# A change to a kernel

A Trainium2 kernel in raw Bass. Each change is traced through the code before it is run; then its result is given, and at the end why.

## The inputs

From the reference program:

~~~python
kernel_name = 'mk_conv_preact_d4_conv_nchw8_r4_adc212'
~~~

The reference program's inputs, by name, type and shape:

~~~text
x: float32 [2, 8, 256, 256]
L0_conv_w1: float32 [8, 256, 1024]
L0_conv_b1: float32 [8, 1024]
L0_conv_w2: float32 [8, 1024, 256]
L0_conv_b2: float32 [8, 256]
L1_conv_weight: float32 [8, 8, 3, 3]
L1_conv_bias: float32 [8]
L2_conv_w1: float32 [8, 256, 1024]
L2_conv_b1: float32 [8, 1024]
L2_conv_w2: float32 [8, 1024, 256]
L2_conv_b2: float32 [8, 256]
L3_conv_w1: float32 [8, 256, 1024]
L3_conv_b1: float32 [8, 1024]
L3_conv_w2: float32 [8, 1024, 256]
L3_conv_b2: float32 [8, 256]
~~~

## The kernel

This version passes the check below. Parts that the changes do not touch are left out, as marked.

~~~python
from contextlib import ExitStack
import concourse.bass as bass
import concourse.mybir as mybir
F32 = mybir.dt.float32
F32R = mybir.dt.float32r
ALU = mybir.AluOpType
ACT = mybir.ActivationFunctionType
AX = mybir.AxisListType
B, C, N, D, H = 2, 8, 256, 256, 1024
PART = 128
DC = D // PART
NC = N // PART
TOK = B * N
HT = H // PART
NPAIR = C // 2
LAYERS = 3
BCOLS = C * HT + C * DC
GN_EPS = 1e-5
RING = 4
KS = 3
ROWS = PART // C
OUTR = ROWS - (KS - 1)
NBLK = -(-D // OUTR)
LASTROW = D + 2 - ROWS
NP = N + 2
DP = D + 2
TILES = -(-NBLK // 2)
CRING = 3
GROUPS = [(-(-PART // OUTR), 6), (16, 9), (NBLK, TILES - 1)]
STORED = [end for end, tile in GROUPS]
# ... lines 31 to 45 left out
HALVED = (C - 1, C, C + 1)
CROSSED = (C, C + 1)
def units(E):
    return 2 * HT if isinstance(E, int) and E in HALVED else HT
def order(P):
    if isinstance(P, int) and 2 * P in CROSSED:
        return [(ee, b * HT + t) for b in range(B) for ee in range(2) for t in range(HT)]
    return [(ee, t) for ee in range(2) for t in range(units(2 * P + ee if isinstance(P, int) else None))]
def slots(E, layer=None):
    return HT * (E + sum(E > h for h in HALVED)) if isinstance(E, int) else (
        HT * E + (len(HALVED) * HT if layer else 0))
def slot_of(E, t, layer=None):
    if isinstance(E, int) and E in CROSSED:
        return slots(C) + (t // HT * 2 + E - C) * HT + t % HT
    return slots(E, layer) + t
def norm_of(E, b):
    return 2 * C + 2 * b + E - C if isinstance(E, int) and E in CROSSED else 2 * E + b
def evicts(E, layer=None):
    return DC * (E + sum(E > h for h in HALVED)) if isinstance(E, int) else (
        DC * E + (len(HALVED) * DC if layer else 0))
def evicts_for(E, b, layer):
    if not isinstance(E, int):
        return evicts(E - 1, layer)
    if E == C - 1:
        return evicts(E) if b else evicts(E - 1)
    if E in CROSSED:
        return evicts(C) + (2 * b + E - C - 1) * DC if b or E > C else evicts(C)
    return evicts(E) - DC if E == C + 2 else evicts(E - 1)
ONE_BATCH = {7: 0, 8: 1, 9: 0, 10: 1}
def batches(J):
    return (ONE_BATCH[J],) if isinstance(J, int) and J in ONE_BATCH else tuple(range(B))
def jobs_weighed(J, late):
    return B * J - sum(J > j for j in ONE_BATCH) if isinstance(J, int) else B * J - (len(ONE_BATCH) if late else 0)
USUAL = dict(sums=0, aggregate=1, mean=3, deviate=3, variance=5, eps=6, scale=7)
def jobs_of(P, ee, f):
    if not isinstance(P, int):
        if f == 0:
            return [(2 * P + ee, USUAL, 2 * P - 2 if ee else 2 * P + 2, P - 1 if ee else NPAIR)]
        return [] if ee else [(P + 7, USUAL, 2 * (P - NPAIR * f) + 2, NPAIR)]
    E = 2 * P + ee
    if E == 0:
        return [(1, dict(sums=4, aggregate=5, mean=6, deviate=6, variance=7), 2, NPAIR)]
    if E == 1:
        return [(1, dict(eps=0, scale=1), 2, NPAIR)]
    if E == 7:
        return [(6, USUAL, 4, 2),
                (7, dict(sums=10, aggregate=11, mean=12, deviate=12, variance=13, eps=13, scale=14), 6, 3)]
    if E == C:
        return [(11, dict(mean=8, deviate=8, variance=10, eps=10, scale=12), 2, NPAIR)]
    if E == C + 1:
        return [(10, dict(sums=0, aggregate=0, mean=2, deviate=2, variance=3, eps=4, scale=4), 0, NPAIR),
                (11, dict(sums=6, aggregate=7), 2, NPAIR)]
    if P >= 5 and ee == 0 and P + 1 < LAYERS * NPAIR:
        return [(P + 7, USUAL, (2 * P + 2) % C, NPAIR)]
    return []
def job_for(P, f):
    if isinstance(P, int):
        return {0: 0, 1: 1, 2: 2, 3: 4, 4: 10}.get(P, P + 6)
    return P if f == 0 else P + 6
def known(value):
    return value if isinstance(value, int) else -1
def norms_of(P, ee, f):
    E = 2 * P + ee
    if isinstance(P, int) and E in HALVED:
        return {C - 1: {}, C: {4: (C + 1, 0, 9), 10: (C + 1, 1, 10), 13: (C + 2, 0, 11)},
                C + 1: {5: (C, 1, 10), 9: (C + 2, 1, 11)}}[E]
    if isinstance(P, int) and E == LAYERS * C - 1:
        return {}
    if ee and f == 0 and not isinstance(P, int):
        J = 2 * P
    else:
        J = job_for(P + 1 if ee else P, f)
    return {2: (E + 1, 0, J), 4: (E + 1, 1, J)}
def split_at(P, ee, t):
    E = 2 * P + ee
    if isinstance(P, int):
        if E == LAYERS * C - 1:
            return None
        if E == C:
            return t + 4 if t < 4 else None
        if E == C + 1:
            return t - HT if t >= HT else None
    return t if t < HT else None
def build(nc, x, w1, b1, w2, b2, cw, cb, out):
    x1_dram = nc.dram_tensor("x1_scratch", (C, DP, TOK), F32, kind="Internal").ap()
    x2_dram = nc.dram_tensor("x2_scratch", (B, NBLK, ROWS, C, N), F32, kind="Internal").ap()
    with ExitStack() as ctx:
        def sb(name, shape, dt=F32, where=ctx):
            return where.enter_context(nc.sbuf_tensor(name, shape, dt))
        def bank(name):
            return ctx.enter_context(nc.psum_tensor(name, [PART, 512], F32))
        def sem(name):
            return ctx.enter_context(nc.semaphore(name))
        XT = sb("XT", [PART, DC, B, C, N])
# ... lines 140 to 145 left out
        XN = sb("XN", [PART, B, DC, N])
# ... lines 147 to 153 left out
        BT = sb("BT", [PART, LAYERS * BCOLS])
        BN = sb("BN", [PART, B, 2, 6])
        MV = sb("MV", [PART, B, 2])
        MEAN = sb("MEAN", [PART, B])
        DM = sb("DM", [PART, B])
        Q = sb("Q", [PART, B])
        VE = sb("VE", [PART, B])
        RS = sb("RS", [PART, B])
        ST = sb("ST", [PART, NPAIR + 1, 2 * B])
        CST = sb("CST", [PART, 2 * B])
        conv_rep = sb("conv_rep", [PART, C, KS * KS])
        conv_out = sb("conv_out", [PART, C * KS * KS])
        member = sb("member", [PART, NPAIR, 2, ROWS])
        group = sb("group", [PART, NPAIR])
        of_group = sb("of_group", [PART, NPAIR, 2])
        conv_bias = sb("conv_bias", [PART, 1])
        conv_mean = sb("conv_mean", [PART, 1])
        conv_abs = sb("conv_abs", [PART, C * KS * KS])
        conv_sum = sb("conv_sum", [PART, 1])
        conv_neg = sb("conv_neg", [PART, C, KS * KS])
        conv_sign = sb("conv_sign", [PART, C, KS * KS])
        diag = sb("diag", [PART, KS, C, ROWS])
        mask = sb("mask", [PART, KS, ROWS])
        band_tap = sb("band_tap", [PART, KS, ROWS, C])
        band_sum = sb("band_sum", [PART, ROWS, C])
        BAND = sb("BAND", [PART, KS, ROWS, C], F32R)
        CN = sb("CN", [PART, 2, 2, NP])
        with ExitStack() as use:
            NAT = sb("NAT", [PART, NPAIR, B, 2, NC, D], F32, use)
        with ExitStack() as use:
            XFIN = sb("XFIN", [PART, 2, DC, B, N], F32, use)
            OUTT = sb("OUTT", [PART, B, NC, D], F32, use)
        XC = sb("XC", [PART, B, NBLK, NP])
        HR = sb("HR", [PART, 2, TOK])
# ... lines 188 to 193 left out
        ACC = [[bank(f"ACC_{i}_{m}") for m in range(DC)] for i in range(2)]
        STAT = bank("STAT")
        TR = bank("TR")
        ROT = [ACC[1][0], ACC[1][1], ACC[0][0], ACC[0][1]]
        x_in = [sem(f"x_in{g}") for g in range(NPAIR)]
        w1_in, w2_in, bias_in, conv_in = sem("w1_in"), sem("w2_in"), sem("bias_in"), sem("conv_in")
        consts, diag_zero = sem("consts"), sem("diag_zero")
# ... lines 201 to 209 left out
        evicted = sem("evicted")
        prep = sem("prep")
# ... lines 212 to 215 left out
        cn_done, chi, clo, conv_mm, cscaled, cadded = (sem("cn_done"), sem("chi"), sem("clo"), sem("conv_mm"),
                                                       sem("cscaled"), sem("cadded"))
# ... lines 218 to 222 left out
        def wait(eng, s, value):
            if not isinstance(value, int) or value > 0:
                eng.wait_ge(s, value)
        def acc(E, ee, b):
            return ACC[(ee + b) % 2 if known(E) == C - 1 else ee]
        def batch_of(E, t):
            return t // HT if units(E) > HT else None
        def width(b):
            return TOK if b is None else N
        def evacuated(i):
            return (in_evac_dve, i // 2 - 2) if i % 2 == 0 else (in_evac_act, i // 2 + 3)
        @block.sync
        def _(sp):
            def load_x(g):
                for b in range(B):
                    sp.dma_start(NAT[:, g, b], x[b, 2 * g:2 * g + 2].rearrange("e (c p) d -> p e c d", p=PART)
                                 ).then_inc(x_in[g], 16)
            def load_w1(f, e, E):
                wait(sp, wlo, 8 * E - 4)
                sp.dma_start(W1raw[:], w1[f][e].rearrange("(c p) h -> p c h", p=PART)).then_inc(w1_in, 16)
            def load_w2(f, e, E):
                wait(sp, wlo, 8 * E)
                sp.dma_start(W2raw[:], w2[f][e].rearrange("(t p) d -> p t d", p=PART)).then_inc(w2_in, 16)
# ... lines 246 to 255 left out
            for i in range(C):
                sp.dma_start(conv_rep[i:PART:C], cw[:, i].rearrange("o a b -> o (a b)").unsqueeze(0)
                             .broadcast_to([ROWS, C, KS * KS])).then_inc(conv_in, 16)
            sp.dma_start(conv_out[:], cw.rearrange("o i a b -> o (i a b)").unsqueeze(0)
                         .broadcast_to([ROWS, C, C * KS * KS])).then_inc(conv_in, 16)
            sp.dma_start(conv_bias[:], cb.unsqueeze(0).unsqueeze(2).broadcast_to([ROWS, C, 1])
                         ).then_inc(conv_in, 16)
            load_x(2)
            load_w2(0, 1, 1)
            load_x(3)
            def store_x1(e, bs, done):
                sp.wait_ge(evicted, evicts(e + 1) - (DC if bs == (0,) else 0))
                cols = slice(bs[0] * N, (bs[-1] + 1) * N)
                rows = x1_dram[e, :, cols].rearrange("r (b n) -> r b n", n=N)
                for i, b in enumerate(bs):
                    sp.dma_start(rows[1:D + 1, i].rearrange("(c p) n -> p c n", p=PART), XT[:, :, b, e]
                                 ).then_inc(done, 16)
                sp.dma_start(rows[0:1], XT[0:1, 0, bs[0]:bs[-1] + 1, e]).then_inc(done, 16)
                sp.dma_start(rows[D + 1:DP], XT[PART - 1:PART, DC - 1, bs[0]:bs[-1] + 1, e]).then_inc(done, 16)
            def load_xc(e, bs, stored, value, done):
                if e == 0:
                    sp.wait_ge(in_tr, B * C)
# ... lines 278 to 281 left out
                for b in bs:
                    rows = x1_dram[e, :, b * N:(b + 1) * N]
                    sp.dma_start(XC[written, b, 0:last, 1:N + 1],
                                 rows[0:OUTR * last].rearrange("(k j) n -> j k n", j=OUTR)).then_inc(done, 16)
                    sp.dma_start(XC[further, b, 0:last - 1, 1:N + 1],
                                 rows[OUTR:OUTR * last].rearrange("(k j) n -> j k n", j=OUTR)[0:KS - 1]
                                 ).then_inc(done, 16)
                    sp.dma_start(XC[further, b, last - 1, 1:N + 1], rows[OUTR * last:OUTR * last + KS - 1]
                                 ).then_inc(done, 16)
                    sp.dma_start(XC[all_rows, b, last, 1:N + 1], rows[LASTROW:DP]).then_inc(done, 16)
            for E in range(2, C + 1):
                f, e = divmod(E, C)
# ... lines 294 to 307 left out
            def read_x2(b, n):
                sp.wait_ge(x2_out[b][n], 16 * (-(-STORED[n] // 2) - (STORED[n - 1] // 2 if n else 0)))
                for k, blocks, j, nj, c, p0 in pieces_back():
                    if k < STORED[n] and (n == 0 or k >= STORED[n - 1]):
                        sp.dma_start(XT[p0:p0 + blocks * nj, c, b],
                                     x2_dram[b, k:k + blocks, j:j + nj].rearrange("k j o n -> k j (o n)")
                                     ).then_inc(x2_in[b], 16)
            for b in range(B):
                for i in range(TILES):
                    sp.wait_ge(cadded, b * TILES + i + 1)
                    own = slice(2 * i, min(2 * i + 2, NBLK))
                    n = sum(2 * i >= end for end in STORED)
# ... lines 320 to 327 left out
            def store_out(e, b, n):
                wait(sp, out_evac, 2 * n - 1 + b)
                sp.dma_start(out[b, e].rearrange("(c p) d -> p c d", p=PART), OUTT[:, b]).then_inc(out_st[b], 16)
# ... lines 331 to 344 left out
        def _(pool):
            nc.gpsimd.memset(ident[:], 0.0).then_inc(diag_zero, 1)
            nc.gpsimd.memset(ones_mean[:], 1.0 / PART).then_inc(consts, 1)
            nc.gpsimd.memset(half[:], -0.5).then_inc(consts, 1)
            nc.gpsimd.memset(diag[:], 0.0).then_inc(diag_zero, 1)
            nc.gpsimd.memset(member[:], 0.0).then_inc(diag_zero, 1)
            pool.wait_ge(diag_zero, 1)
            nc.gpsimd.affine_select(out=ident[:], in_=ident[:], compare_op=ALU.not_equal, fill=1.0, base=0,
                                    pattern=[[-1, PART]], channel_multiplier=1).then_inc(consts, 1)
            pool.wait_ge(diag_zero, 3)
            for kw in range(KS):
                nc.gpsimd.affine_select(out=diag[:, kw], in_=diag[:, kw], compare_op=ALU.not_equal, fill=1.0,
                                        base=C * (1 - kw), pattern=[[-1, C], [-C, ROWS]], channel_multiplier=1
                                        ).then_inc(consts, 1)
            nc.gpsimd.affine_select(out=member[:], in_=member[:], compare_op=ALU.not_equal, fill=1.0, base=0,
                                    pattern=[[-2, NPAIR], [-1, 2], [-C, ROWS]], channel_multiplier=1
                                    ).then_inc(consts, 1)
            def rstd(J, bs=slice(0, B)):
                wait(pool, ve_done, J + 1)
                nc.gpsimd.tensor_tensor(RS[:, bs], VE[:, bs], half[:, bs], ALU.pow).then_inc(rs_done, 1)
            def normalise_tile(q):
                b, i = divmod(q, TILES)
                own = slice(2 * i, min(2 * i + 2, NBLK))
                wait(pool, clo, q - 1)
                nc.gpsimd.tensor_scalar(CN[:, q % 2, 0:own.stop - own.start], XC[:, b, own], CST[:, b:b + 1],
                                        CST[:, B + b:B + b + 1], ALU.mult, ALU.add).then_inc(cn_done, 1)
            with pool.Fori(0, 7) as J:
                rstd(J)
            rstd(7, slice(0, 1))
            for q in range(B * TILES):
                if q % TILES == 0:
                    pool.wait_ge(cst_done, 2 + 2 * (q // TILES))
                    pool.wait_ge(pads, 2 + 2 * (q // TILES))
                normalise_tile(q)
                if q == 7:
# ... lines 380 to 386 left out
        def _(act):
            def x_evac(i):
                e, b = divmod(i, B)
                act.wait_ge(in_tr, i + 1)
                if i < 4:
                    act.wait_ge(bn_done, i + 1)
                src = ROT[i] if i < 4 else TR
                nc.scalar.activation(XT[:, :, b, e], src[:].rearrange("p (c n) -> p c n", c=DC), ACT.Copy
                                     ).then_inc(in_evac_act, 1)
            def w_hi(E, par, k, layer):
                if k < 4:
                    wait(act, w1_in, 16 * (E + 1))
                    wait(act, g1_done, slots(E - 1, layer) if known(E) != C + 2 else slots(E) - HT)
                    c, hh = divmod(k, 2)
                    at = slice(hh * 512, hh * 512 + 512)
                    dst, src = W1h[:, par, c, at], W1raw[:, c, at]
                else:
                    wait(act, w2_in, 16 * (E + 1))
                    wait(act, g2_done, slots(E - 1, layer) if known(E) != C + 2 else slots(E) - HT)
                    at = slice(2 * (k - 4), 2 * (k - 4) + 2)
                    dst, src = W2h[:, par, at], W2raw[:, at]
                nc.scalar.activation(dst, src, ACT.Copy).then_inc(whi, 1)
            def norm(E, par, e, b, J, layer):
                wait(act, st_done, J + 1)
                m = norm_of(E, b)
                wait(act, xlo, m if known(E) == C + 1 else m - 1)
                at = XT[:, :, b, e] if isinstance(e, int) else XT[:, :, b, bass.ds(e, 1)]
                nc.scalar.activation(XN[:, b], at, ACT.Identity, bias=ST[:, NPAIR, B + b:B + b + 1],
                                     scale=ST[:, NPAIR, b:b + 1]).then_inc(xn_done, 1)
                wait(act, xn_done, m + 1)
                wait(act, g1_done, slots(E - 1, layer) if known(E) != C + 2 else slot_of(C, (b + 1) * HT - 1) + 1)
                nc.scalar.activation(Xh[:, par, :, b], XN[:, b], ACT.Copy).then_inc(xhi, 1)
            def gelu(E, t, func, col, layer):
                s, n = slot_of(E, t, layer), width(batch_of(E, t))
                wait(act, g1_done, s + 1)
                wait(act, hlo, s - 1)
                nc.scalar.activation(HR[:, t % 2, 0:n], G1[t % 2][:, 0:n], func, bias=BT[:, bass.ds(col, 1)]
                                     ).then_inc(gelu_done, 1)
                wait(act, gelu_done, s + 1)
                wait(act, g2_done, s - RING + 1)
                nc.scalar.activation(Hh[:, t % RING, 0:n], HR[:, t % 2, 0:n], ACT.Copy).then_inc(hhi, 1)
            def out_evac_step(E, b):
                n = E - 2 * C
                wait(act, out_tr, 2 * n + b + 1)
                wait(act, out_st[b], 16 * n)
                nc.scalar.activation(OUTT[:, b].rearrange("p c d -> p (c d)"), TR[:], ACT.Copy
                                     ).then_inc(out_evac, 1)
            def pair(P, f, func):
                for ee, t in order(P):
                    E, e = 2 * P + ee, 2 * (P - NPAIR * f) + ee
                    norms = norms_of(P, ee, f)
                    gelu(E, t, func, BCOLS * f + HT * e + t % HT, f)
                    k = split_at(P, ee, t)
                    if k is not None:
                        w_hi(E + 1, 1 - ee, k, f)
                    if t in norms:
                        En, b, J = norms[t]
                        en = En % C if isinstance(En, int) else e + 1
                        norm(En, En % 2 if isinstance(En, int) else 1 - ee, en, b, J, f)
                    if known(E) == 0 and t in (0, 2):
                        x_evac(4 + t)
                    if known(E) == 1 and t % 2 == 0:
                        x_evac(8 + t)
                    if f == 2 and t in (5, 7):
                        if not isinstance(P, int) or E > 2 * C:
                            out_evac_step(E - 1, (t - 5) // 2)
            act.wait_ge(consts, 2)
            nc.scalar.activation(gelu_table[:], half[:], ACT.Gelu_apprx_tanh)
            for i in range(4):
# ... lines 456 to 458 left out
            for b in range(B):
                norm(0, 0, 0, b, 0, 0)
            for k in range(4, 8):
                w_hi(0, 0, k, 0)
            act.wait_ge(bias_t, 1)
            pair(0, 0, ACT.Gelu_apprx_tanh)
            with act.Fori(1, 3) as P:
                pair(P, 0, ACT.Gelu_apprx_tanh)
            pair(3, 0, ACT.Gelu_apprx_tanh)
            act.wait_ge(prep, 5 + KS)
            act.wait_ge(g2_done, slots(C))
            for q in range(B * TILES + 2):
                if q < B * TILES:
                    w = 1 if q % TILES == TILES - 1 else 2
                    wait(act, cn_done, q + 1)
                    wait(act, conv_mm, q - CRING + 1)
                    nc.scalar.activation(Ch[:, q % CRING, 0:w], CN[:, q % 2, 0:w], ACT.Copy).then_inc(chi, 1)
                if q >= 2:
                    w = N if (q - 2) % TILES == TILES - 1 else 2 * N
                    wait(act, conv_mm, q - 1)
                    bank_q = ROT[(q - 2) % 4][:, 0:w]
                    nc.scalar.activation(bank_q, bank_q, ACT.Identity, bias=conv_bias[:, 0:1],
                                         scale=conv_mean[:, 0:1]).then_inc(cscaled, 1)
                if q == 20:
                    norm(C, 0, 0, 0, 9, 1)
            for k in range(4):
                w_hi(C + 1, 1, k, 1)
            pair(4, 1, ACT.Gelu_apprx_tanh)
            for P in range(5, 8):
                pair(P, 1, ACT.Gelu_apprx_tanh)
            pair(8, 2, ACT.Gelu)
            with act.Fori(9, 11) as P:
                pair(P, 2, ACT.Gelu)
            pair(11, 2, ACT.Gelu)
            for b in range(B):
                out_evac_step(3 * C - 1, b)
        @block.vector
        def _(dve):
            def x_evac(i):
                e, b = divmod(i, B)
                dve.wait_ge(in_tr, i + 1)
                nc.vector.tensor_copy(XT[:, :, b, e], TR[:].rearrange("p (c n) -> p c n", c=DC)
                                      ).then_inc(in_evac_dve, 1)
            def sums(J, e):
                for b in batches(J):
                    for i in range(2):
                        at = XT[:, :, b, e + i] if isinstance(e, int) else XT[:, :, b, bass.ds(e + i, 1)]
                        nc.vector.bn_stats(BN[:, b, i], at).then_inc(bn_done, 1)
            def sums_done(J, late=False):
                wait(dve, bn_done, 2 * (jobs_weighed(J, late) + len(batches(J))))
            def aggregate(J):
                for b in batches(J):
                    nc.vector.bn_aggr(MV[:, b], BN[:, b].rearrange("p i s -> p (i s)")).then_inc(mv_done, 1)
            def deviate(J):
                bs = batches(J)
                own = slice(bs[0], bs[-1] + 1)
                wait(dve, mean_mm, J + 1)
                nc.vector.tensor_copy(MEAN[:, own], STAT[:, own])
                nc.vector.tensor_tensor(DM[:, own], MV[:, own, 0], STAT[:, own], ALU.subtract).then_inc(dm_done, 1)
                wait(dve, dm_done, J + 1)
                for b in bs:
                    nc.vector.scalar_tensor_tensor(Q[:, b:b + 1], DM[:, b:b + 1], DM[:, b:b + 1], MV[:, b, 1:2],
                                                   ALU.mult, ALU.add).then_inc(q_done, 1)
            def add_eps(J):
                bs = batches(J)
                wait(dve, var_mm, J + 1)
                nc.vector.tensor_scalar(VE[:, bs[0]:bs[-1] + 1], STAT[:, B + bs[0]:B + bs[-1] + 1], GN_EPS, None,
                                        ALU.add).then_inc(ve_done, 1)
            def scale_shift(J, slot):
                bs = batches(J)
                own = slice(bs[0], bs[-1] + 1)
                wait(dve, rs_done, J + 1)
                at = slice(slot, slot + 1) if isinstance(slot, int) else bass.ds(slot, 1)
                nc.vector.tensor_copy(ST[:, at, own], RS[:, own].unsqueeze(1))
                nc.vector.scalar_tensor_tensor(ST[:, at, B + bs[0]:B + bs[-1] + 1], MEAN[:, own].unsqueeze(1), -1.0,
                                               RS[:, own].unsqueeze(1), ALU.mult, ALU.mult).then_inc(st_done, 1)
            def w_lo(E, par, k):
                wait(dve, whi, 8 * E + k + 1)
                if k < 4:
                    c, hh = divmod(k, 2)
                    at = slice(hh * 512, hh * 512 + 512)
                    dst, src, high = W1l[:, par, c, at], W1raw[:, c, at], W1h[:, par, c, at]
                else:
                    at = slice(2 * (k - 4), 2 * (k - 4) + 2)
                    dst, src, high = W2l[:, par, at], W2raw[:, at], W2h[:, par, at]
                nc.vector.tensor_tensor(dst, src, high.bitcast(F32), ALU.subtract).then_inc(wlo, 1)
            def x_lo(E, par, b):
                wait(dve, xhi, norm_of(E, b) + 1)
                nc.vector.tensor_tensor(Xl[:, par, :, b], XN[:, b], Xh[:, par, :, b].bitcast(F32), ALU.subtract
                                        ).then_inc(xlo, 1)
            def h_lo(E, t, layer):
                n = width(batch_of(E, t))
                wait(dve, hhi, slot_of(E, t, layer) + 1)
                nc.vector.tensor_tensor(Hl[:, t % RING, 0:n], HR[:, t % 2, 0:n],
                                        Hh[:, t % RING, 0:n].bitcast(F32), ALU.subtract).then_inc(hlo, 1)
            def evict(E, par, e, f, b=None):
                wait(dve, g2_done, slot_of(E, HT - 1 if b is None else (b + 1) * HT - 1, f) + 1)
                if f == 2:
                    wait(dve, out_tr, 2 * (E - 2 * C) - 2)
                n = width(b)
                for m in range(DC):
                    bs = slice(0, B) if b is None else slice(b, b + 1)
                    at = XT[:, m, bs, e] if isinstance(e, int) else XT[:, m, bs, bass.ds(e, 1)]
                    dst = XFIN[:, par, m] if f == 2 else at
                    nc.vector.scalar_tensor_tensor(
                        dst, acc(E, par, b or 0)[m][:, 0:n].rearrange("p (b n) -> p b n", n=N),
                        BT[:, bass.ds(BCOLS * f + C * HT + DC * e + m, 1)],
                        at, ALU.add, ALU.add).then_inc(evicted, 1)
            def to_partitions(b):
                nc.vector.tensor_tensor(of_group[:], ST[:, 0:NPAIR, b:2 * B:B],
                                        group[:].unsqueeze(2).broadcast_to([PART, NPAIR, 2]), ALU.mult
                                        ).then_inc(cst_done, 1)
                dve.wait_ge(cst_done, 2 * b + 1)
                nc.vector.tensor_reduce(CST[:, b:2 * B:B], of_group[:].rearrange("p g s -> p s g"), AX.X, ALU.add
                                        ).then_inc(cst_done, 1)
            def double_edges(b):
                dve.wait_ge(xc_in, 16 * 8 * (C - 1))
                dve.wait_ge(xc_last[b], 16 * 4)
                nc.vector.tensor_copy(XC[:, b, :, 0:1], XC[:, b, :, 1:2]).then_inc(pads, 1)
                nc.vector.tensor_copy(XC[:, b, :, NP - 1:NP], XC[:, b, :, N:N + 1]).then_inc(pads, 1)
            def pair(P, f):
                for ee, t in order(P):
                    E, e = 2 * P + ee, 2 * (P - NPAIR * f) + ee
                    jobs, norms = jobs_of(P, ee, f), norms_of(P, ee, f)
                    for J, steps, src, slot in jobs:
                        if steps.get("aggregate") == t and steps["sums"] != t:
                            sums_done(J, f > 0)
                    if known(E) in CROSSED and t % HT == 2:
                        if (ee, t) != (0, 2):
                            evict(E - 1 if ee else E + 1, 1 - ee, 1 - ee, f, t // HT if ee else 0)
                    elif known(E) == C + 2 and t == 2:
                        evict(E - 1, 1, e - 1, f, 1)
                    elif t == 2 and known(E) != 0:
                        if known(E) == 2 * C:
                            evict(E - 1, 1 - ee, C - 1, 1)
                        else:
                            evict(E - 1, 1 - ee, e - 1, f)
                    elif t == HT + 2:
                        evict(E, ee, e, f, 0)
                    h_lo(E, t, f)
                    k = split_at(P, ee, t)
                    if k is not None:
                        w_lo(E + 1, 1 - ee, k)
                    for J, steps, src, slot in jobs:
                        if steps.get("sums") == t:
                            if known(E) == 0:
                                for i in (7, 8):
                                    dve.wait_ge(*evacuated(i))
                            if known(J) == 10:
                                dve.wait_ge(x2_in[1], 16 * len(pieces_back()))
                            if known(J) == 7:
                                dve.wait_ge(evicted, evicts(C) - DC)
                            elif f == 0 and ee:
                                wait(dve, evicted, evicts(2 * P, 0))
                            elif known(P) == 7 or f == 2:
                                wait(dve, evicted, evicts(2 * P - 4, 1))
                            sums(J, src)
                        if steps.get("aggregate") == t:
                            if steps["sums"] == t:
                                sums_done(J, f > 0)
                            aggregate(J)
                        if steps.get("deviate") == t:
                            deviate(J)
                        if steps.get("eps") == t:
                            add_eps(J)
                        if steps.get("scale") == t:
                            if not (f == 0 and ee and known(E) != 1) and known(J) != 10:
                                wait(dve, xn_done, 2 * (2 * P + 1) + 2)
                            scale_shift(J, slot)
                    if t in norms:
                        En, b, J = norms[t]
                        x_lo(En, En % 2 if isinstance(En, int) else 1 - ee, b)
                    if known(E) == 0 and t in (1, 3):
                        x_evac(4 + t)
                    if known(E) == 1 and t % 2 == 1:
                        x_evac(8 + t)
                    if known(E) == C - 1 and t == 14:
                        dve.wait_ge(st_done, 8)
                        to_partitions(0)
            for i in range(4):
                e, b = divmod(i, B)
                dve.wait_ge(in_tr, i + 1)
                nc.vector.bn_stats(BN[:, b, e], ROT[i][:]).then_inc(bn_done, 1)
            sums_done(0)
            aggregate(0)
            deviate(0)
            w_lo(0, 0, 0)
            add_eps(0)
            w_lo(0, 0, 1)
            scale_shift(0, NPAIR)
            for k in (2, 3):
                w_lo(0, 0, k)
            for b in range(B):
                x_lo(0, 0, b)
            dve.wait_ge(bias_tr, LAYERS)
            nc.vector.tensor_copy(BT[:], TR[:, 0:LAYERS * BCOLS]).then_inc(bias_t, 1)
            for k in range(4, 8):
                w_lo(0, 0, k)
            dve.wait_ge(bias_t, 1)
            pair(0, 0)
            dve.wait_ge(conv_in, 16 * (C + 2))
            dve.wait_ge(consts, 4 + KS)
            nc.vector.tensor_scalar(conv_neg[:], conv_rep[:], 0.0, None, ALU.is_lt).then_inc(prep, 1)
            nc.vector.scalar_tensor_tensor(conv_abs[:], conv_out[:], -1.0, conv_out[:], ALU.mult, ALU.max,
                                           accum_out=conv_sum[:]).then_inc(prep, 1)
            for kw in range(KS):
                nc.vector.tensor_reduce(mask[:, kw], diag[:, kw].rearrange("p c j -> p j c"), AX.X, ALU.add
                                        ).then_inc(prep, 1)
            nc.vector.tensor_reduce(group[:], member[:].rearrange("p g i j -> p g (i j)"), AX.X, ALU.add
                                    ).then_inc(prep, 1)
            dve.wait_ge(prep, 3 + KS)
            nc.vector.scalar_tensor_tensor(conv_sign[:], conv_rep[:], 0.0, conv_neg[:], ALU.is_gt, ALU.subtract
                                           ).then_inc(prep, 1)
            nc.vector.tensor_scalar(conv_mean[:], conv_sum[:], 1.0 / (C * KS * KS), None, ALU.mult).then_inc(prep, 1)
            dve.wait_ge(prep, 5 + KS)
            done = 5 + KS
            sign = conv_sign[:].rearrange("p o (a b) -> p a b o", a=KS)
            for kh in range(KS):
                for kw in range(KS):
                    nc.vector.tensor_tensor(band_tap[:, kw],
                                            sign[:, kh, kw:kw + 1].broadcast_to([PART, ROWS, C]),
                                            mask[:, kw].unsqueeze(2).broadcast_to([PART, ROWS, C]), ALU.mult
                                            ).then_inc(prep, 1)
                done += KS
                dve.wait_ge(prep, done)
                nc.vector.tensor_tensor(band_sum[:], band_tap[:, 0], band_tap[:, 1], ALU.add).then_inc(prep, 1)
                done += 1
                dve.wait_ge(prep, done)
                nc.vector.tensor_tensor(BAND[:, kh], band_sum[:], band_tap[:, 2], ALU.add).then_inc(prep, 1)
                done += 1
                dve.wait_ge(prep, done)
            for i in (B * C - 1, B * C):
                dve.wait_ge(*evacuated(i))
            with dve.Fori(1, 3) as P:
                pair(P, 0)
            pair(3, 0)
            double_edges(0)
            for q in range(B * TILES + 2):
                if q < B * TILES:
                    w = 1 if q % TILES == TILES - 1 else 2
                    wait(dve, chi, q + 1)
                    nc.vector.tensor_tensor(Cl[:, q % CRING, 0:w], CN[:, q % 2, 0:w],
                                            Ch[:, q % CRING, 0:w].bitcast(F32), ALU.subtract).then_inc(clo, 1)
                if q >= 2:
                    b, i = divmod(q - 2, TILES)
                    own = slice(2 * i, min(2 * i + 2, NBLK))
                    w = own.stop - own.start
                    wait(dve, cscaled, q - 1)
                    at = XC[:, b, own, 1:N + 1]
                    nc.vector.tensor_tensor(at, ROT[(q - 2) % 4][:, 0:w * N].rearrange("p (k n) -> p k n", k=w),
                                            at, ALU.add).then_inc(cadded, 1)
                if q == 1:
                    evict(C - 1, 1, C - 1, 0, 1)
                if q == 2:
                    dve.wait_ge(evicted, evicts(C))
                    sums(8, C - 2)
                if q == 3:
                    sums_done(8)
                    aggregate(8)
                if q == 4:
                    deviate(8)
                if q == 6:
                    add_eps(8)
                if q == 8:
                    scale_shift(8, NPAIR - 1)
                    dve.wait_ge(st_done, 9)
                    to_partitions(1)
                    double_edges(1)
                if q == 16:
                    dve.wait_ge(x2_in[0], 16 * len(pieces_back()))
                    sums(9, 0)
                    sums_done(9)
                    aggregate(9)
                if q == 17:
                    deviate(9)
                if q == 18:
                    add_eps(9)
                    scale_shift(9, NPAIR)
                if q == 21:
                    x_lo(C, 0, 0)
            for k in range(4):
                w_lo(C + 1, 1, k)
            pair(4, 1)
            for P in range(5, 8):
                pair(P, 1)
            pair(8, 2)
            with dve.Fori(9, 11) as P:
                pair(P, 2)
            pair(11, 2)
            evict(3 * C - 1, 1, C - 1, 2)
        @block.tensor
        def _(pe):
            def x_transpose(i):
                e, b = divmod(i, B)
                if i % (2 * B) == 0:
                    pe.wait_ge(x_in[e // 2], 32)
                if i == 4:
                    pe.wait_ge(bias_t, 1)
                if i > 4:
                    pe.wait_ge(*evacuated(i))
                dst = ROT[i] if i < 4 else TR
                for c in range(DC):
# ... lines 761 to 765 left out
            def mean_over_partitions(J, late=False):
                bs = batches(J)
                wait(pe, mv_done, jobs_weighed(J, late) + len(bs))
                wait(pe, ve_done, J)
                nc.tensor.matmul(STAT[:, bs[0]:bs[-1] + 1], ones_mean[:], MV[:, bs[0]:bs[-1] + 1, 0], start=True,
                                 stop=True).then_inc(mean_mm, 1)
            def variance_over_partitions(J, late=False):
                bs = batches(J)
                wait(pe, q_done, jobs_weighed(J, late) + len(bs))
                nc.tensor.matmul(STAT[:, B + bs[0]:B + bs[-1] + 1], ones_mean[:], Q[:, bs[0]:bs[-1] + 1], start=True,
                                 stop=True).then_inc(var_mm, 1)
            def g1(E, ee, t, layer):
                b = batch_of(E, t)
                wait(pe, gelu_done, slot_of(E, t, layer) - 1)
                if t % HT == 0:
                    wait(pe, xlo, norm_of(E, B - 1 if b is None else b) + 1)
                    wait(pe, wlo, 8 * E + 4)
                t8 = t % HT
                col = slice(t8 * PART, (t8 + 1) * PART)
                parts = [(w, xx, c) for c in range(DC) for w, xx in ((W1l, Xh), (W1h, Xl), (W1h, Xh))]
                for n, (w, xx, c) in enumerate(parts):
                    rhs = xx[:, ee, c].rearrange("p b n -> p (b n)") if b is None else xx[:, ee, c, b]
                    ins = nc.tensor.matmul(G1[t % 2][:, 0:width(b)], w[:, ee, c, col], rhs,
                                           start=n == 0, stop=n == len(parts) - 1)
                ins.then_inc(g1_done, 1)
            def g2(E, ee, t, layer):
                b = batch_of(E, t)
                n, s, t8 = width(b), slot_of(E, t, layer), t % HT
                banks = acc(E, ee, b or 0)
                wait(pe, hhi, s + 1)
                if t8 == 0:
                    wait(pe, wlo, 8 * E + 8)
                    wait(pe, evicted, evicts_for(E, b, layer))
                for m in range(DC):
                    col = slice(m * PART, (m + 1) * PART)
                    high = Hh[:, t % RING, 0:n]
                    nc.tensor.matmul(banks[m][:, 0:n], W2l[:, ee, t8, col], high, start=t8 == 0, stop=False)
                    nc.tensor.matmul(banks[m][:, 0:n], W2h[:, ee, t8, col], high, start=False, stop=False)
                wait(pe, hlo, s + 1)
                for m in range(DC):
                    col = slice(m * PART, (m + 1) * PART)
                    ins = nc.tensor.matmul(banks[m][:, 0:n], W2h[:, ee, t8, col], Hl[:, t % RING, 0:n],
                                           start=False, stop=t8 == HT - 1)
                ins.then_inc(g2_done, 1)
            def out_transpose(E, par, b):
                n = E - 2 * C
                wait(pe, evicted, evicts(E + 1, 2))
                wait(pe, out_evac, 2 * n + b)
                for r in range(NC):
                    for c in range(DC):
                        at = r * D + c * PART
                        ins = nc.tensor.transpose(TR[:, at:at + PART], XFIN[:, par, c, b, r * PART:(r + 1) * PART],
                                                  ident[:])
                ins.then_inc(out_tr, 1)
            def pair(P, f):
                steps_of_pair = order(P)
                for u, (ee, t) in enumerate(steps_of_pair):
                    E = 2 * P + ee
                    g1(E, ee, t, f)
                    if u >= 2:
                        ee2, t2 = steps_of_pair[u - 2]
                        g2(2 * P + ee2, ee2, t2, f)
                    elif not (known(E) in (0, C)):
                        g2(E - 1, 1, t + units(E - 1) - 2, f)
                    for J, steps, src, slot in jobs_of(P, ee, f):
                        if steps.get("mean") == t:
                            mean_over_partitions(J, f > 0)
                        if steps.get("variance") == t:
                            variance_over_partitions(J, f > 0)
                    if known(E) == 0 and t < 4:
                        x_transpose(4 + t)
                    if known(E) == 1:
                        x_transpose(8 + t)
                    if f == 2 and t in (4, 6) and (not isinstance(P, int) or E > 2 * C):
                        out_transpose(E - 1, 1 - ee, t // 2 - 2)
            def drain(E, f):
                for t in (units(E) - 2, units(E) - 1):
                    g2(E, 1, t, f)
            pe.wait_ge(consts, 3)
            for i in range(4):
                x_transpose(i)
            mean_over_partitions(0)
            variance_over_partitions(0)
            pe.wait_ge(bias_in, 16 * 2 * LAYERS)
            for f in range(LAYERS):
                nc.tensor.transpose(TR[:, f * BCOLS:(f + 1) * BCOLS], bias_rows[:, f, :], ident[0:BCOLS, 0:BCOLS]
                                    ).then_inc(bias_tr, 1)
            pair(0, 0)
            with pe.Fori(1, 3) as P:
                pair(P, 0)
            pair(3, 0)
            drain(C - 1, 0)
            pe.wait_ge(prep, 5 + KS + KS * (KS + 2))
            for q in range(B * TILES):
                w = 1 if q % TILES == TILES - 1 else 2
                if q == 4:
                    mean_over_partitions(8)
                if q == 6:
                    variance_over_partitions(8)
                if q == 17:
                    mean_over_partitions(9)
                if q == 18:
                    variance_over_partitions(9)
                if q == 2:
                    pe.wait_ge(evicted, evicts(C))
                wait(pe, clo, q + 1)
                wait(pe, cadded, q - 3)
                parts = [(xx, kh) for kh in range(KS) for xx in (Cl, Ch)]
                for n, (xx, kh) in enumerate(parts):
                    ins = nc.tensor.matmul(ROT[q % 4][:, 0:w * N].rearrange("p (k n) -> p k n", k=w),
                                           BAND[:, kh].rearrange("p j o -> p (j o)"),
                                           xx[:, q % CRING, 0:w, kh:kh + N], start=n == 0, stop=n == len(parts) - 1)
                ins.then_inc(conv_mm, 1)
            pair(4, 1)
            pair(5, 1)
            with pe.Fori(6, 8) as P:
                pair(P, 1)
            pair(8, 2)
            with pe.Fori(9, 11) as P:
                pair(P, 2)
            pair(11, 2)
# ... lines 887 to 889 left out
_INS = {"x": (B, C, N, D)}
for _l in ("L0", "L2", "L3"):
    _INS.update({f"{_l}_conv_w1": (C, D, H), f"{_l}_conv_b1": (C, H), f"{_l}_conv_w2": (C, H, D),
                 f"{_l}_conv_b2": (C, D)})
_INS.update({"L1_conv_weight": (C, C, KS, KS), "L1_conv_bias": (C,)})
def kernel(**inputs):
    import numpy as np
# ... lines 897 to 900 left out
    for name, shape in _INS.items():
        arrays[f"in_{name}"] = np.ascontiguousarray(inputs[name])
        t[name] = nc.dram_tensor(f"in_{name}", shape, F32, kind="ExternalInput").ap()
    out = nc.dram_tensor("out_x", (B, C, N, D), F32, kind="ExternalOutput").ap()
# ... lines 905 to 910 left out
~~~

## The check

Each version is built for the chip and then run in the instruction-level simulator with its race detector on. The run must end, and the outputs must be finite and agree with the reference within bounds. A version can fail by a data race, a semaphore race, a deadlock, NaN or inf, wrong values, a read of memory that it has not written, or a refusal by the build. The simulator fills memory that was never written with NaN and refuses most reads of bytes that still belong to an earlier tile.

## Change 1, to the kernel above

~~~diff
--- before.py
+++ after.py
@@ -91,7 +91,7 @@
         return [(6, USUAL, 4, 2),
                 (7, dict(sums=10, aggregate=11, mean=12, deviate=12, variance=13, eps=13, scale=14), 6, 3)]
     if E == C:
-        return [(11, dict(mean=8, deviate=8, variance=10, eps=10, scale=12), 2, NPAIR)]
+        return [(11, dict(mean=9, deviate=9, variance=11, eps=11, scale=12), 2, NPAIR)]
     if E == C + 1:
         return [(10, dict(sums=0, aggregate=0, mean=2, deviate=2, variance=3, eps=4, scale=4), 0, NPAIR),
                 (11, dict(sums=6, aggregate=7), 2, NPAIR)]
@@ -473,14 +473,14 @@
                     wait(act, cn_done, q + 1)
                     wait(act, conv_mm, q - CRING + 1)
                     nc.scalar.activation(Ch[:, q % CRING, 0:w], CN[:, q % 2, 0:w], ACT.Copy).then_inc(chi, 1)
+                if q == 19:
+                    norm(C, 0, 0, 0, 9, 1)
                 if q >= 2:
                     w = N if (q - 2) % TILES == TILES - 1 else 2 * N
                     wait(act, conv_mm, q - 1)
                     bank_q = ROT[(q - 2) % 4][:, 0:w]
                     nc.scalar.activation(bank_q, bank_q, ACT.Identity, bias=conv_bias[:, 0:1],
                                          scale=conv_mean[:, 0:1]).then_inc(cscaled, 1)
-                if q == 20:
-                    norm(C, 0, 0, 0, 9, 1)
             for k in range(4):
                 w_hi(C + 1, 1, k, 1)
             pair(4, 1, ACT.Gelu_apprx_tanh)
@@ -576,6 +576,35 @@
                 dve.wait_ge(xc_last[b], 16 * 4)
                 nc.vector.tensor_copy(XC[:, b, :, 0:1], XC[:, b, :, 1:2]).then_inc(pads, 1)
                 nc.vector.tensor_copy(XC[:, b, :, NP - 1:NP], XC[:, b, :, N:N + 1]).then_inc(pads, 1)
+            def signs_and_means():
+                dve.wait_ge(conv_in, 16 * (C + 2))
+                dve.wait_ge(consts, 4 + KS)
+                nc.vector.tensor_scalar(conv_neg[:], conv_rep[:], 0.0, None, ALU.is_lt).then_inc(prep, 1)
+                nc.vector.scalar_tensor_tensor(conv_abs[:], conv_out[:], -1.0, conv_out[:], ALU.mult, ALU.max,
+                                               accum_out=conv_sum[:]).then_inc(prep, 1)
+                for kw in range(KS):
+                    nc.vector.tensor_reduce(mask[:, kw], diag[:, kw].rearrange("p c j -> p j c"), AX.X, ALU.add
+                                            ).then_inc(prep, 1)
+                nc.vector.tensor_reduce(group[:], member[:].rearrange("p g i j -> p g (i j)"), AX.X, ALU.add
+                                        ).then_inc(prep, 1)
+                dve.wait_ge(prep, 3 + KS)
+                nc.vector.scalar_tensor_tensor(conv_sign[:], conv_rep[:], 0.0, conv_neg[:], ALU.is_gt, ALU.subtract
+                                               ).then_inc(prep, 1)
+                nc.vector.tensor_scalar(conv_mean[:], conv_sum[:], 1.0 / (C * KS * KS), None, ALU.mult
+                                        ).then_inc(prep, 1)
+            def band(kh):
+                before = 5 + KS + kh * (KS + 2)
+                dve.wait_ge(prep, before)
+                sign = conv_sign[:].rearrange("p o (a b) -> p a b o", a=KS)
+                for kw in range(KS):
+                    nc.vector.tensor_tensor(band_tap[:, kw],
+                                            sign[:, kh, kw:kw + 1].broadcast_to([PART, ROWS, C]),
+                                            mask[:, kw].unsqueeze(2).broadcast_to([PART, ROWS, C]), ALU.mult
+                                            ).then_inc(prep, 1)
+                dve.wait_ge(prep, before + KS)
+                nc.vector.tensor_tensor(band_sum[:], band_tap[:, 0], band_tap[:, 1], ALU.add).then_inc(prep, 1)
+                dve.wait_ge(prep, before + KS + 1)
+                nc.vector.tensor_tensor(BAND[:, kh], band_sum[:], band_tap[:, 2], ALU.add).then_inc(prep, 1)
             def pair(P, f):
                 for ee, t in order(P):
                     E, e = 2 * P + ee, 2 * (P - NPAIR * f) + ee
@@ -632,6 +661,10 @@
                         x_evac(4 + t)
                     if known(E) == 1 and t % 2 == 1:
                         x_evac(8 + t)
+                    if known(E) == 1 and t == 6:
+                        signs_and_means()
+                    if known(E) == C - 2 and t in (2, 6):
+                        band(1 if t == 2 else 2)
                     if known(E) == C - 1 and t == 14:
                         dve.wait_ge(st_done, 8)
                         to_partitions(0)
@@ -656,37 +689,7 @@
                 w_lo(0, 0, k)
             dve.wait_ge(bias_t, 1)
             pair(0, 0)
-            dve.wait_ge(conv_in, 16 * (C + 2))
-            dve.wait_ge(consts, 4 + KS)
-            nc.vector.tensor_scalar(conv_neg[:], conv_rep[:], 0.0, None, ALU.is_lt).then_inc(prep, 1)
-            nc.vector.scalar_tensor_tensor(conv_abs[:], conv_out[:], -1.0, conv_out[:], ALU.mult, ALU.max,
-                                           accum_out=conv_sum[:]).then_inc(prep, 1)
-            for kw in range(KS):
-                nc.vector.tensor_reduce(mask[:, kw], diag[:, kw].rearrange("p c j -> p j c"), AX.X, ALU.add
-                                        ).then_inc(prep, 1)
-            nc.vector.tensor_reduce(group[:], member[:].rearrange("p g i j -> p g (i j)"), AX.X, ALU.add
-                                    ).then_inc(prep, 1)
-            dve.wait_ge(prep, 3 + KS)
-            nc.vector.scalar_tensor_tensor(conv_sign[:], conv_rep[:], 0.0, conv_neg[:], ALU.is_gt, ALU.subtract
-                                           ).then_inc(prep, 1)
-            nc.vector.tensor_scalar(conv_mean[:], conv_sum[:], 1.0 / (C * KS * KS), None, ALU.mult).then_inc(prep, 1)
-            dve.wait_ge(prep, 5 + KS)
-            done = 5 + KS
-            sign = conv_sign[:].rearrange("p o (a b) -> p a b o", a=KS)
-            for kh in range(KS):
-                for kw in range(KS):
-                    nc.vector.tensor_tensor(band_tap[:, kw],
-                                            sign[:, kh, kw:kw + 1].broadcast_to([PART, ROWS, C]),
-                                            mask[:, kw].unsqueeze(2).broadcast_to([PART, ROWS, C]), ALU.mult
-                                            ).then_inc(prep, 1)
-                done += KS
-                dve.wait_ge(prep, done)
-                nc.vector.tensor_tensor(band_sum[:], band_tap[:, 0], band_tap[:, 1], ALU.add).then_inc(prep, 1)
-                done += 1
-                dve.wait_ge(prep, done)
-                nc.vector.tensor_tensor(BAND[:, kh], band_sum[:], band_tap[:, 2], ALU.add).then_inc(prep, 1)
-                done += 1
-                dve.wait_ge(prep, done)
+            band(0)
             for i in (B * C - 1, B * C):
                 dve.wait_ge(*evacuated(i))
             with dve.Fori(1, 3) as P:
@@ -699,6 +702,12 @@
                     wait(dve, chi, q + 1)
                     nc.vector.tensor_tensor(Cl[:, q % CRING, 0:w], CN[:, q % 2, 0:w],
                                             Ch[:, q % CRING, 0:w].bitcast(F32), ALU.subtract).then_inc(clo, 1)
+                if q == 17:
+                    deviate(9)
+                if q == 18:
+                    scale_shift(9, NPAIR)
+                if q == 20:
+                    x_lo(C, 0, 0)
                 if q >= 2:
                     b, i = divmod(q - 2, TILES)
                     own = slice(2 * i, min(2 * i + 2, NBLK))
@@ -719,7 +728,7 @@
                     deviate(8)
                 if q == 6:
                     add_eps(8)
-                if q == 8:
+                if q == 7:
                     scale_shift(8, NPAIR - 1)
                     dve.wait_ge(st_done, 9)
                     to_partitions(1)
@@ -730,12 +739,7 @@
                     sums_done(9)
                     aggregate(9)
                 if q == 17:
-                    deviate(9)
-                if q == 18:
                     add_eps(9)
-                    scale_shift(9, NPAIR)
-                if q == 21:
-                    x_lo(C, 0, 0)
             for k in range(4):
                 w_lo(C + 1, 1, k)
             pair(4, 1)
@@ -864,7 +868,6 @@
                     variance_over_partitions(8)
                 if q == 17:
                     mean_over_partitions(9)
-                if q == 18:
                     variance_over_partitions(9)
                 if q == 2:
                     pe.wait_ge(evicted, evicts(C))
~~~

### Trace

1. The diff, in order.
 - `jobs_of(E == C)`: job 11 moves mean/deviate 8→9 and variance/eps 10→11; scale stays 12. Touches STAT, MV, MEAN, DM, Q, VE.
 - ACT conv loop: `norm(C, 0, 0, 0, 9, 1)` goes from the end of q=20 to q=19, ahead of that trip's `cscaled`. Touches XN, Xh, xn_done, xhi.
 - DVE: new `signs_and_means()` and `band(kh)` hold the old prep code. They are called at E=1 t=6, after `pair(0, 0)` (kh 0), and at E=6 t=2 and t=6. Semaphore prep.
 - The old block is removed; `band(0)` replaces it.
 - DVE conv loop: `deviate(9)` q=17, `scale_shift(9)` q=18 and `x_lo(C,0,0)` q=20 come before `cadded`; job 8's scale and edges move 8→7; `add_eps(9)` moves 18→17.
 - PE: `variance_over_partitions(9)` moves 18→17.

2. Constants: ROWS=16, OUTR=14, NBLK=19, TILES=10. Conv tiles are q=0..19; the ACT and DVE loops run q=0..21.

3. Job 11. Pair 4 runs (0,0..7), (1,0..7), (0,8..15), (1,8..15). Sums and aggregate sit at (1,6) and (1,7), so they precede (0,9). PE's mean at (0,9) waits for mv_done 22−4+2=20 and ve_done 11; job 10's add_eps was at (1,4). DVE's deviate at t=9 follows h_lo(9), whose hhi needs g1(9), issued by PE before the mean. PE's variance at t=11 waits for q_done 20, given by DVE at t=9; the g2(9) before it needs hlo from t=9. DVE's eps at t=11 waits for var_mm 12. Does scale at t=12 still precede its use? It waits for rs_done 12 and xn_done 20; `norm(C+1,1,10)` on ACT at t=10 has m=19 and makes xn_done 20. The consumer is `13: (C + 2, 0, 11)`, one step later. No loop of waits.

4. Moved `signs_and_means` at E=1 t=6. Are its inputs certain to arrive? It waits for `conv_in` 160 and `consts` 7. SP issues the conv loads before `load_w2(0, 1, 1)`. DVE passed `w_lo(1, 1, 4)` in E=0, which needs whi 13, hence w2_in 32, hence SP past the conv loads. The DMAs therefore were issued and the wait ends. Pool's consts are ones_mean, half, ident, three diag and member: seven, all before its first rstd. The inputs are separate tensors outside the NAT/XC reuse.

5. prep counts. neg 1, abs 2, masks 3–5, group 6, wait 6, sign 7, mean 8. `band(0)` waits 8, its taps reach 11, wait 11, sum 12, wait 12, BAND 13. `band(1)` begins with wait 13, then 16 and 17, ending 18; `band(2)` waits 18, ending 23. PE waits 5+3+15=23 and ACT waits 8. The removed closing wait after each BAND write returns as the next band's opening wait, so band_tap is not overwritten while BAND reads it. The Trainium skill's VectorE page warns that DRAIN does not make a same-engine read-after-write safe; each producer here is covered by an explicit prep wait. `mask` and `group` are covered by wait 8 in `band(0)`, long before `to_partitions(0)` at E=7.

6. Does a band run exactly once? `known(E)` is −1 inside the Fori pairs, and `pair(3, 0)` is a Python call, so E=6 occurs once, at t=2 and t=6. E=1 occurs once. The `evacuated(i)` waits before the Fori remain.

7. Job 8 at q=7. add_eps(8) at q=6 gives ve_done 9. Pool's body at `if q == 7:` is left out. Wherever rstd(8) stands up to tile 9, Pool needs at most clo 8, and DVE issues Cl(7), the eighth clo, before waiting for rs_done 9. Tile 10 needs cst_done 4, so rstd(8) must stand before that. `to_partitions(1)` waits st_done 9, then cst_done 3 between its two operations. It writes CST columns 1 and 3 while Pool reads 0 and 2.

8. `double_edges(1)` at q=7 waits for `xc_last[1]`. Its source is evict(7, b=1) at q=1. At the new place six cadded have been given instead of seven. The printed SP flow runs E=2..C before its first cadded wait, which fits the load going out early; part of that loop is left out. No printed line ties this load to the seventh cadded.

9. Job 9 at q=16 and 17. DVE ends q=16 with x2_in[0], sums and aggregate. PE reaches q=17 after conv 16, which needed clo 17 and cadded 13. It runs mean(9): mv_done 16+1=17, ve_done 9. It then sits on q_done 17. Can PE's standstill block deviate(9)? DVE at q=17 needs chi 18; ACT's Ch(17) needs cn_done 18 and conv_mm 15, and conv 16 has been issued. Deviate then needs mean_mm 10, already issued. It yields q_done 17 and PE goes on. cadded(15) needs cscaled 16, whose conv_mm 16 is available. add_eps(9) needs var_mm 10. The ring closes without a cycle.

10. STAT collisions. The PSUM page's rule is to guard by bank × quadrant. The variance write waits for q_done, which follows DVE's wait on dm_done after both STAT reads; add_eps reads after var_mm; the next mean, job 10, waits for ve_done 10. All STAT accesses of job 9 alternate under semaphores.

11. scale_shift(9) at q=18, after Cl(18), waits rs_done 10. Pool's rstd(9) is unseen, but even after tile 19 Pool needs only clo 18, which DVE's q=17 gave. Cl(18) needs chi 19, from ACT q=18. MEAN column 0 was written in q=17; the chain add_eps → ve_done → rstd → rs_done lies between, as a real semaphore path after it. ST slot NPAIR is rewritten only after its early readers: jobs 6, 7 and 8 do not use it, and E=7's norms were over before the conv loop.

12. ACT q=19. Ch(19) is issued first, needing cn_done 20 and conv_mm 17. norm then waits st_done 10, from DVE q=18. DVE's cadded(16) at q=18 needs cscaled 17, given by ACT q=18, so DVE is not waiting on the blocked ACT. m=16, so it waits xlo 15, covering the old XN[:,0] reader (norm 14). xn_done 17 orders XN before Xh; g1_done 56 is the end of E=6, the last reader of Xh parity 0. XT[:, :, 0, 0] comes from x2_in[0], reached through sums → st_done.

13. DVE q=19 needs chi 20, issued before the norm; cadded(17) needs cscaled 18, issued after it. DVE q=20's x_lo waits xhi 17, from ACT q=19, then cadded(18) needs cscaled 19 from ACT q=20, which waits only conv_mm 19. PE's conv 18 and 19 need cadded 15 and 16 and clo 19 and 20. Trips 20 and 21 end the drain. x_lo's Xl write is ordered by the same g1_done through xhi.

14. Forecast: no operand changes engine or memory, and every moved read keeps its producer. The riskiest access is ACT's norm ahead of cscaled; it closes because `deviate(9)` and `scale_shift(9, NPAIR)` precede DVE's cadded(17), which needs cscaled 18. Remaining doubt lies in left-out Pool and SP lines. A pass is expected.

Verdict before the run: it passes the check (chance of passing: 88 in 100).

### Result

The version failed with a data race.

~~~text
PsumBankConflict: PSUM bank conflict (core 0): PE WRITE(ACC_0_0) and the earlier DVE READ(ACC_0_0) both use PSUM bank 2, partitions 0-31, and nothing orders them: the earlier instruction is DVE instruction #374 and engine PE is only synchronized with DVE instructions through #373.
Prior Instruction I-3622 : DVE TensorTensor wait:S[cscaled]>=19 out=[dt.float32@XC_set+9031:[[9804, 128], [258, 2], [1, 256]]] in=[dt.float32@ACC_0_0_set:[[512, 128], [1, 512]], dt.float32@XC_set+9031:[[9804, 128], [258, 2], [1, 256]]] op=AluOpType.add  update:S[cadded]++1
Current Instruction I-5784 :  PE Matmult wait:S[evicted]>=18 out=[dt.float32@ACC_0_0_set:[[512, 128], [1, 256]]] in=[dt.float32r@Hh_set:[[2048, 128], [1, 256]], dt.float32r@W2l_set:[[4096, 128], [1, 128]]] start_tensor_calc=True stop_tensor_calc=False tile_size=(128, 128) tile_position=(0, 0) 
~~~

## Trying a fix

The message pairs DVE's `cadded` add of conv tile 18 (its own wait is cscaled 19) with the first matmul of `g2(C, 0, 0, 1)`, which waits for evicted 18. `ROT[18 % 4]` is `ACC[0][0]`, the bank that g2 overwrites. `evicts_for` gives evicts(C) = 18, already reached near q=2, and hhi comes from ACT, whose waits before it, direct or through PE, reach DVE no later than `x_lo`, so neither covers this read. PE's only late tie to DVE is xlo 17 at `g1(C, 0, 0, 1)`. Formerly x_lo stood at q=21 after both last adds. The change put `x_lo(C, 0, 0)` at q=20 before the add, so xlo 17 ends at #373 and #374 is left out. Tile 19, read from `ACC[0][1]` at q=21, is exposed alike. PE needs cadded 20 before this g2; placed there, the wait keeps x_lo early and the first g1 steps free. `ACC[1]` holds tiles 16 and 17, still covered.

~~~diff
--- before.py
+++ after.py
@@ -801,4 +801,6 @@
                     wait(pe, wlo, 8 * E + 8)
                     wait(pe, evicted, evicts_for(E, b, layer))
+                    if known(E) == C:
+                        wait(pe, cadded, B * TILES)
                 for m in range(DC):
                     col = slice(m * PART, (m + 1) * PART)
~~~

`cadded` reaches exactly 20 after tile 19's add, so both `ACC[0]` banks are read out before g2 starts. No cycle arises: PE has issued every conv matmul, ACT's last `cscaled` needs only conv_mm 20, and DVE's q=21 add needs only that. The repeated wait at t=8 is already met. Remaining risk is a later fault hidden by this one, chiefly job 11's shifted steps, whose recounted waits 20 and 12 hold. Chance of passing: 90 in 100.

The patched version passed the check.

The pass confirms that cadded 20 orders the last two conv adds before `g2`, and shows no second fault; it was not run on a chip. The wait cures the race and keeps every moved line. It gives up starting `g2` for E=8, and the PE work behind it, before tile 19's add. `pe.wait_ge(cadded, B * TILES)` before `pair(4, 1)` would also do, but would hold back the first `g1` steps as well.

## Why change 1 failed

The rule is the PSUM page's in the Trainium skill: guard PSUM by bank and quadrant with semaphores, so a new writer on another engine needs an ordering, direct or through other waits, behind the bank's last reader. Before the change that cover was indirect: `x_lo` followed all the adds on DVE, and `g1` waited for it. An overlap on a chip raises an error and corrupts reads; whether one occurs here was not run, and ACT's later work lies between.

The trace in hindsight. Step 13 stopped short. It placed `x_lo` ahead of "cadded(18)" and wrote "Trips 20 and 21 end the drain", having tested the last adds only for deadlock; its remark on the Xl write holds but does not concern the banks. It did not ask which later PE work this `x_lo` releases, or what its old place had ordered. Step 1 had even listed the move ahead of `cadded`.

The printed `wait(pe, cadded, q - 3)` shows the gap: PE's own count of the adds stops at 16 when its conv loop ends, four short of the total.

Step 10 checked bank ordering for STAT alone, and step 14 named the early norm as the riskiest access, whereas the exposed one was `g2`'s write after the loop. Step 14 was also wrong to place the remaining doubt in the left-out Pool and SP lines: every line that decides this race is printed. The deadlock counts of steps 9, 12 and 13 do stand: the patched version ran to the end with those moves in place.

To carry over. When an instruction that increments a semaphore moves ahead of others on its engine, list the older instructions its waiters had relied on it to cover, and check that each one's accesses, in SBUF and in PSUM, are still ordered before the next conflicting access by another engine, directly or through other waits, also past the end of the loop. In PSUM a conflict is counted by bank and quadrant.
